# A change to a kernel

A Trainium2 kernel in raw Bass. Each change is traced through the code before it is run; then its result is given, and at the end why.

## The inputs

From the reference program:

~~~python
kernel_name = 'mk_decoder_preln_d1_seqx_r4_9ad3fe'
~~~

The reference program's inputs, by name, type and shape:

~~~text
x: float32 [16, 128, 256]
ctx_1024: float32 [16, 128, 256]
L0_attn_latent_w: float32 [256, 72]
L0_attn_latent_b: float32 [72]
L0_attn_Wd_w: float32 [16, 256, 72]
L0_attn_Wd_b: float32 [16, 72]
L0_attn_out_w: float32 [1152, 256]
L0_attn_out_b: float32 [256]
L0_xattn_w: float32 [1, 1, 256]
L0_xattn_u: float32 [1, 1, 256]
L0_ffn_router_w: float32 [8, 256]
L0_ffn_w_gate: float32 [8, 512, 256]
L0_ffn_w_up: float32 [8, 512, 256]
L0_ffn_w_down: float32 [8, 256, 512]
~~~

## The kernel

This version passes the check below. Parts that the changes do not touch are left out, as marked.

~~~python
import numpy as np
import concourse.bass as bass
from concourse import mybir
from contextlib import ExitStack
B, T, C = 16, 128, 256
H, L = 16, 72
NE, F = 8, 512
GB = 4
NG = B // GB
NU = NG * 16
EPS = 1e-5
TN = B * T
TW = 256
CAP = TN + TW
NT = (2 * TN + NE * (TW - 1)) // TW
PHASES = [-(-(2 * n - NE * (TW - 1)) // TW) for n in (TN * 3 // 4, TN * 7 // 8)] + [NT]
# ... lines 17 to 23 left out
UNITS = [(k, g, hq, b0 + b) for k, (g, hq, b0, nb) in enumerate(BLOCKS) for b in range(nb)]
LAST_UNIT = {k: n for n, (k, *_) in enumerate(UNITS)}
def phase(j):
    return sum(j >= z for z in PHASES)
def schedule():
# ... lines 29 to 69 left out
    def transposed(kind, g, b0, nb):
        for k in range(2):
            yield from tr_turn()
            emit("tx", kind, g, b0, nb, k)
# ... lines 74 to 217 left out
    def turn(n, k=1):
        for _ in range(k):
            now[0] += 1
            credit[0] = min(credit[0] + st["share"], st["share"] + 0.1)
            for i, parts_ in enumerate(beside):
# ... lines 223 to 230 left out
    def finish(n, until):
        st["rush"] = True
        while not until():
            assert any(p and p[0][0] <= n for p in beside)
            for i, parts_ in enumerate(beside):
# ... lines 236 to 242 left out
    st.update(rush=False, quick=False)
    q_steps = {}
    for k in range(1, len(BLOCKS)):
        a, b = max(0, LAST_UNIT.get(k - 2, 0)), LAST_UNIT[k - 1] - 1
        for m, j in enumerate(range(0, 4, GB // BLOCKS[k][3])):
            q_steps.setdefault(min(b, a + m), []).append((k, j))
    waiting, loaded = [], [False]
    def load_w(j, k):
        if j < NT:
            if phase(j) in planned:
                emit("lw", j, k)
# ... lines 254 to 288 left out
    st.update(quick=True, pace=PACE_TILES, share=SHARE_TILES, gap=GAP_TILES)
# ... lines 290 to 322 left out
        emit("up", j, 1)
        beside_turn(j + 3)
        split_w(j, 2)
        emit("sh", j, 1)
        beside_turn(j + 3)
        if j:
            emit("dn", j - 1)
        beside_turn(j + 3)
    emit("dn", NT - 1)
    return order
class Waits:
    def __init__(self, eng):
        self.eng, self.met = eng, {}
    def wait_ge(self, sem, value):
        if value > self.met.get(id(sem), 0):
            self.met[id(sem)] = value
            self.eng.wait_ge(sem, value)
def build(nc, x, ctxin, lw, lb, wd, wdb, ow, ob, xw, xu, rw, wf, out, xs, xd):
    fp32 = mybir.dt.float32
    f32r = mybir.dt.float32r
    i32 = mybir.dt.int32
    ALU = mybir.AluOpType
    ACT = mybir.ActivationFunctionType
    AX = mybir.AxisListType
    ORDER = schedule()
    place, total = {}, {}
# ... lines 349 to 354 stand in the diff
        return sum(s[0] == name for s in ORDER[:at])
    ctx = ExitStack()
    with ctx:
        def sb(name, shape, dt=fp32, stack=ctx):
            return stack.enter_context(nc.sbuf_tensor(name, shape, dt))
        def sem(name):
            return ctx.enter_context(nc.semaphore(name))
        X = sb("X", [128, B, C])
        XN = sb("XN", [128, GB, C])
        EX = sb("EX", [128, GB, C])
        WK = [sb(f"WK{i}", [128, GB, C]) for i in range(2)]
        arena = sb("arena", [128, 3072])
# ... lines 367 to 373 stand in the diff
        Mr = sb("Mr", [128, GB, NE], f32r)
        SL = sb("SL", [128, NG, 2, GB], i32)
        PI = sb("PI", [1, 2 * NT], i32)
        TKS = sb("TKS", [128, NG, 2, GB, 2])
        TK = sb("TK", [128, NT, 2, 2])
        with ExitStack() as s0:
# ... lines 380 to 386 stand in the diff
        KT = [sb(f"KT{i}", [L, 512], fp32, s1) for i in range(2)]
        V = [sb(f"V{i}", [128, 2, GB, L], f32r, s1) for i in range(2)]
        Vf = sb("Vf", [128, GB, L], fp32, s1)
        qT = [sb(f"qT{i}", [L, 4, 512], fp32, s1) for i in range(2)]
        Ow = sb("Ow", [L, 2, H, C], f32r, s1)
        Lw = sb("Lw", [128, 2, 2, L], f32r, s1)
        obr = sb("obr", [1, 2, C], f32r, s1)
        onr = sb("onr", [1, 128], f32r, s1)
        EB = [sb(f"EB{i}", [128, 4, 128], fp32, s1) for i in range(2)]
        PT = sb("PT", [128, 2, 512], f32r, s1)
        ZT = sb("ZT", [L, 2, 512], f32r, s1)
        maskr = sb("maskr", [128, 4, 128], f32r, s1)
        identr = sb("identr", [128, 128], f32r, s1)
        s1.close()
        xnTs = [xnTa, xnTb]
        WF = [sb(f"WF{i}", [128, 2, 3072], f32r) for i in range(2)]
        WR = [arena, sb("WR1", [128, 3072])]
        XG = [cxa[:, 512 * i:512 * i + 512].rearrange("p (a c) -> p a c", a=2) for i in range(NX)]
        GT = [sb(f"GT{i}", [128, 2, 2, TW], f32r) for i in range(2)]
        SG = [sb(f"SG{i}", [128, 512]) for i in range(2)]
        HF = [sb(f"HF{i}", [128, 512]) for i in range(2)]
        HR = [sb(f"HR{i}", [128, 2, 4, TW], f32r) for i in range(2)]
        Y = [sb(f"Y{i}", [128, 2, C]) for i in range(2)]
        P = [ctx.enter_context(nc.psum_tensor(f"P{i}", [128, 512], fp32)) for i in range(6)]
        PO = ctx.enter_context(nc.psum_tensor("PO", [128, 2, 512], fp32))
        QB, SB, PTB, YB, TR = P[0], [P[1], P[2]], P[3], P[4], P[5]
# ... lines 413 to 434 left out
        ew = piece(2)
        rwf = piece(16)
        rt = piece(14 * 32).rearrange("p (n b e) -> p n b e", n=14, e=NE)
        io = piece(32).rearrange("p (b e) -> p b e", e=NE)
        ios = piece(32).rearrange("p (b e) -> p b e", e=NE)
        obf = piece(256)
        RUN = piece(NE)
        ecap = piece(NE)
        jio = piece(NT)
        big = piece(NT * NE).rearrange("p (j e) -> p j e", e=NE)
        big2 = piece(NT * NE).rearrange("p (j e) -> p j e", e=NE)
        pl = piece(16 * NE).rearrange("p (n e) -> p n e", e=NE)
        pj = piece(8 * NT).rearrange("p (n j) -> p n j", j=NT)
        assert off[0] <= 1794
        rWd = arena[:, 0:2304].rearrange("p (k h l) -> p k h l", k=2, h=H)
        rOw = raw[:, :].rearrange("p (h c) -> p h c", h=H)
        rLw = arena[:, 2304:2304 + 2 * L].rearrange("p (k l) -> p k l", k=2)
        mf = EX[:, 0:2, :].rearrange("p a (b s) -> p (a b) s", s=128)
        ut_f = EX[:, 2, 0:128]
        pad = EX[:, 3, 0:144].rearrange("p (a c) -> p a c", c=2)
        xv = x.rearrange("b t c -> t b c")
        cv = ctxin.rearrange("b t c -> t b c")
        ov = out.rearrange("b t c -> t b c")
        outr = out.rearrange("b t c -> (b t) c")
        ep, ev, FA, FB, FC = (arena[:, 518 * i:518 * i + 517] for i in range(5))
        cu, cw = cxa[:, 1024:1536], cxa[:, 1536:2048]
        epv = ep[:, 0:516].rearrange("p (b j) -> p b j", j=129)[:, :, 1:129]
        evv = ev[:, 0:516].rearrange("p (b j) -> p b j", j=129)[:, :, 1:129]
        cuv, cwv = (a[:, 0:512].rearrange("p (b j) -> p b j", j=128) for a in (cu, cw))
        trv = TR[:, :].rearrange("p (b j) -> p b j", j=128)
        def fwd(a):
            return a[:, 0:516].rearrange("p (b j) -> p b j", j=129)[:, :, 0:128]
        def bwd(a):
            return a[:, 1:517].rearrange("p (b j) -> p b j", j=129)[:, :, 1:129]
        s_x = [sem(f"x_loaded{g}") for g in range(NG)]
        s_small, s_wd, s_ow, s_ctx = sem("small_loaded"), sem("wd_loaded"), sem("ow_loaded"), sem("ctx_loaded")
        s_fill = sem("padding_filled")
        s_cpool, s_cact, s_cdve = sem("pool_constants"), sem("act_constants"), sem("dve_constants")
# ... lines 473 to 479 stand in the diff
        s_q, s_qt = sem("queries"), sem("queries_ready")
        s_S, s_max, s_exp, s_rcp, s_prob = sem("scores"), sem("row_max"), sem("exps"), sem("row_rcp"), sem("probs")
        s_T, s_pthi, s_ptlo = sem("probs_transposed"), sem("pt_hi"), sem("pt_lo")
        s_Y, s_zthi, s_ztlo = sem("mixed"), sem("zt_hi"), sem("zt_lo")
        s_O, s_add = sem("projected"), sem("x1_added")
        s_w1, s_wexp, s_evv, s_wcu, s_wcw = sem("ctx_transposed"), sem("ek"), sem("ekv"), sem("cur_k"), sem("cur_kv")
        s_scan, s_wsum, s_wrcp, s_wb, s_wk = sem("scans"), sem("wkv_sums"), sem("wkv_rcp"), sem("wkv_transposed"), sem("wkv_ready")
        s_nr, s_sig, s_ex, s_x2p, s_x2d = sem("half_rstd"), sem("gate"), sem("gated"), sem("x2_by_pool"), sem("x2_by_dve")
        s_lg, s_lgc, s_r2, s_rexp, s_rank, s_run, s_slot, s_wgt = (sem(n) for n in (
            "logits", "logits_copied", "choices", "gate_exps", "ranks", "run_counts", "slots", "weights"))
        s_pe_, s_pr = sem("plan_experts"), sem("plan_rows")
        s_xd = [sem(f"xd_stored{i}") for i in range(5)]
        s_sc = [sem(f"slots_scattered{i}") for i in range(5)]
        s_out = [sem(f"x2_stored{i}") for i in range(5)]
        s_tk = [sem(f"tokens_loaded{i}") for i in range(4)]
        s_wf = [[sem(f"w_loaded{i}_{k}") for k in range(3)] for i in range(2)]
        s_xg = [sem(f"rows_gathered{i}") for i in range(NX)]
        s_whi, s_wlo = [sem(f"w_hi{k}") for k in range(3)], [sem(f"w_lo{k}") for k in range(3)]
        s_tg, s_gthi, s_gtlo = sem("rows_transposed"), sem("gt_hi"), sem("gt_lo")
        s_up, s_silu, s_h, s_hrhi, s_hrlo = sem("gate_up"), sem("silu"), sem("hidden"), sem("hr_hi"), sem("hr_lo")
# ... lines 500 to 507 stand in the diff
        bn_count, sig_before, heads = {}, {}, {}
        q_heads = 0
        x2_count = {"p": 0, "d": 0}
        x2_at = {}
        for at, s in enumerate(ORDER):
            name, a = s[0], s[1:]
# ... lines 514 to 520 stand in the diff
                last = (s_vf, nth(*s))
            elif name == "w1":
                last = (s_evv, nth(*s))
            elif name == "wb":
                last = (s_wk, nth(*s))
            elif name == "lgc":
                last = (s_lgc, nth(*s))
            elif name == "r3":
                last = (s_run, nth(*s))
            elif name == "q":
                q_heads += GB // BLOCKS[a[0]][3]
                heads[s] = q_heads
            elif name == "x2":
                who = "d" if a[3] else "p"
                x2_count[who] += 1
                x2_at[a[0], a[2]] = (s_x2d if a[3] else s_x2p, x2_count[who])
            elif name == "nmb":
                xn_free[a[0], a[1], a[2]] = last_xn
# ... lines 539 to 546 stand in the diff
            return 1 + max(n for n, u in enumerate(UNITS) if u[1] == g)
        def q_upto(g):
            return max(nth(*s) for s in heads if BLOCKS[s[1]][0] == g)
        def sync_program(e):
            sp = Waits(e)
            x_load = lambda g: e.dma_start(X[:, GB * g:GB * g + GB, :], xv[:, GB * g:GB * g + GB, :]).then_inc(s_x[g], 16)
            x_load(0)
            for dst, src in ((lbc[0:L, :], lb.rearrange("(l a) -> l a", a=1)),
                             (lbb, lb.rearrange("(a l) -> a l", a=1).broadcast_to([128, L])),
                             (wdb_s[0:L, :], wdb), (xws, xw), (xus, xu), (rwf, rw),
                             (obf[0:1, :], ob.rearrange("(a c) -> a c", a=1)), (rLw, lw)):
                e.dma_start(dst, src).then_inc(s_small, 16)
            e.dma_start(rWd, wd).then_inc(s_wd, 16)
            e.dma_start(rOw, ow).then_inc(s_ow, 16)
            for g in range(1, NG):
                x_load(g)
            sp.wait_ge(s_padset, 2)
            for k in range(2):
                e.dma_start(xs.rearrange("(a p r) c -> a p (r c)", a=2, p=128)[k], EX[:, 3, 0:144]).then_inc(s_fill, 16)
            sp.wait_ge(s_rowset, 1)
            e.dma_start(xd[TN:TN + 1, :], WK[0][0:1, 0, :]).then_inc(s_fill, 16)
            def load_ctx(g):
                if g == 0:
                    sp.wait_ge(s_owhi, 4)
                    sp.wait_ge(s_owlo, 4)
                else:
# ... lines 573 to 583 left out
            def load_w(j, k):
# ... lines 585 to 595 left out
                v = e.value_load(PI[0:1, j:j + 1], min_val=0, max_val=NE - 1)
                e.dma_start(WR[i][:, a:b], wf[bass.ds(v, 1), :, a:b].rearrange("a p n -> (a p) n")).then_inc(s_wf[i][k], 16)
            def load_tk(j):
# ... lines 599 to 604 left out
                v = e.value_load(PI[0:1, NT + j:NT + j + 1], min_val=0, max_val=NE * CAP - TW)
                e.dma_start(TK[:, j, :, :], xs[bass.ds(v, TW), :].rearrange("(p a) c -> p a c", a=2)).then_inc(s_tk[j % 4], 16)
            for name, *a in ORDER:
# ... lines 608 to 611 left out
                elif name == "xd":
                    store_xn(*a)
                elif name == "lw":
                    load_w(*a)
                elif name == "ltk":
                    load_tk(*a)
            sp.wait_ge(s_acc, 32 * NT)
            for i in range(5):
                sp.wait_ge(s_sc[i], SCATTERS[i])
                sp.wait_ge(s_out[i], 16)
                sp.wait_ge(s_xd[i], 16)
        def tensor_program(e):
            pe = Waits(e)
            def mm3(o, lt, rt_, start, stop, skip=False):
                for n, (a, b) in enumerate(((0, 0), (0, 1), (1, 0))):
                    r = e.matmul(o, lt(a), rt_(b), start=start and n == 0, stop=stop and n == 2, skip_group_check=skip)
                return r
            def tr_wait(*s):
                if tr_free[s]:
                    pe.wait_ge(*tr_free[s])
            def transpose_xn(kind, g, b0, nb, k):
                pe.wait_ge(s_xn, 2 * nth("xn", kind, g, b0, nb - 2))
                pe.wait_ge(s_cpool, POOLC["ident"])
                tr_wait("tx", kind, g, b0, nb, k)
                for b in range(b0, b0 + nb):
                    p = e.transpose(TR[:, 128 * b:128 * b + 128], XN[:, b, 128 * k:128 * k + 128], ident[:, :])
# ... lines 638 to 644 stand in the diff
                for k in range(2):
                    p = mm3(TR[0:L, :], lambda a: Lw[:, a, k, :], lambda a: xnT[:, a, k, :], k == 0, k == 1)
                p.then_inc(s_kt, 1)
            def values(g, h):
                xnT = xnTs[g % 2]
                if h == 0:
                    tr_wait("va", g, h)
                for b in (2 * h, 2 * h + 1):
                    for k in range(2):
                        p = mm3(TR[:, L * b:L * b + L], lambda a: xnT[:, a, k, 128 * b:128 * b + 128],
                                lambda a: Lw[:, a, k, :], k == 0, k == 1)
                p.then_inc(s_va, 1)
            def queries(k, j0, alt):
                g, hq, b0, nb = BLOCKS[k]
# ... lines 659 to 665 stand in the diff
                c = slice(128 * b0, 128 * b0 + W)
                for m, j in enumerate(range(j0, j0 + GB // nb)):
                    for k_ in range(2):
                        p = mm3(Q[0:L, W * m:W * m + W], lambda a: Wd[:, a, k_, 4 * hq + j, :], lambda a: xnT[:, a, k_, c], k_ == 0, k_ == 1)
                p.then_inc(s_q, 1)
            def scores(n):
                kb, g, hq, b = UNITS[n]
                i, S, k_ = kb % 2, SB[n % 2], KT[g % 2]
                c = 128 * (b - BLOCKS[kb][2])
                pe.wait_ge(s_cact, ACTC["mask"])
                pe.wait_ge(s_exp, 4 * (n - 1))
                e.matmul(S[:, :], identr[:, :], maskr[:, :, :].rearrange("p a b -> p (a b)"), start=True, stop=False, skip_group_check=True)
                pe.wait_ge(s_qt, q_done(kb))
                pe.wait_ge(s_kth, nth("kt", g))
                for j in range(4):
                    p = e.matmul(S[:, 128 * j:128 * j + 128], qT[i][:, j, c:c + 128], k_[:, 128 * b:128 * b + 128],
                                 start=False, stop=True, skip_group_check=True)
                p.then_inc(s_S, 1)
            def transpose_probs(n):
                pe.wait_ge(s_prob, n + 1)
                pe.wait_ge(s_ptlo, n)
                for j in range(4):
                    p = e.transpose(PTB[:, 128 * j:128 * j + 128], EB[n % 2][:, j, :], ident[:, :])
                p.then_inc(s_T, 1)
            def mix(n):
                _, g, hq, b = UNITS[n]
# ... lines 692 to 696 left out
                pe.wait_ge(s_ztlo, n)
                mm3(YB[0:L, :], lambda a: v[:, a, b, :], lambda a: PT[:, a, :], True, True).then_inc(s_Y, 1)
            def project(n):
                k, g, hq, b = UNITS[n]
                o = PO[:, b // 2, 256 * (b % 2):256 * (b % 2) + 256]
                if hq == 0:
                    pe.wait_ge(s_cdve, DVEC["ob"])
                    pe.wait_ge(s_add, before("add", ORDER.index(("O", n))))
                    for a in range(2):
                        e.matmul(o, onr[:, :], obr[:, a, :], start=a == 0 and b % 2 == 0, stop=False, skip_group_check=True)
                pe.wait_ge(s_ztlo, n + 1)
                pe.wait_ge(s_owlo, hq + 1)
                for j in range(4):
                    p = mm3(o, lambda a: ZT[:, a, 128 * j:128 * j + 128], lambda a: Ow[:, a, 4 * hq + j, :], False, j == 3, skip=True)
                p.then_inc(s_O, 1)
            def transpose_ctx(g, k):
                pe.wait_ge(s_ctx, 16 * (g + 1))
                tr_wait("w1", g, k)
                for b in range(GB):
                    p = e.transpose(TR[:, 128 * b:128 * b + 128], CX[:, b, 128 * k:128 * k + 128], ident[:, :])
                p.then_inc(s_w1, 1)
            def transpose_wkv(g, k):
                pe.wait_ge(s_wsum, 5 * nth("wa", g, k))
                tr_wait("wb", g, k)
                for b in range(GB):
                    p = e.transpose(TR[:, 128 * b:128 * b + 128], cwv[:, b, :], ident[:, :])
# ... lines 723 to 734 stand in the diff
                pe.wait_ge(s_cact, ACTC["onem"])
                tr_wait("r3", g, b0, nb)
                e.matmul(TR[:, 0:NE * nb], Utr[:, :], Mr[:, 0:nb, :].rearrange("p b e -> p (b e)"), start=True, stop=False, skip_group_check=True)
                for b in range(1, nb + 1):
                    for b_ in range(b):
                        z = b == nb and b_ == b - 1
                        p = e.matmul(TR[:, NE * b:NE * b + NE], onem[:, :], Mr[:, b_, :], start=False, stop=z, skip_group_check=True)
                p.then_inc(s_rank, 1)
            def transpose_rows(j):
                pe.wait_ge(s_xg[j % NX], 32 * (j // NX + 1))
                if j:
                    pe.wait_ge(s_gtlo, j)
                else:
                    pe.wait_ge(s_ztlo, NU)
                for k in range(2):
                    for a in range(2):
                        p = e.transpose(TG[:, 256 * k + 128 * a:256 * k + 128 * a + 128], XG[j % NX][:, a, 128 * k:128 * k + 128], ident[:, :])
                p.then_inc(s_tg, 1)
            def gate_up(j, n):
                w, x_ = WF[j % 2], GT[j % 2]
                gate = w[:, :, 0:1024].rearrange("p a (k f) -> p a k f", k=2)
                up = w[:, :, 1024:2048].rearrange("p a (k f) -> p a k f", k=2)
                u = 2 * j + n
                pe.wait_ge(s_gtlo, j + 1)
                if u < 2:
# ... lines 760 to 763 left out
                for bank, m, k0 in ((GP[n], gate, 0), (UP[n], up, 1)):
                    pe.wait_ge(s_wlo[k0], j + 1)
                    for q in range(2):
                        fc = 2 * n + q
                        for k in range(2):
                            p = mm3(bank[:, TW * q:TW * q + TW], lambda a: m[:, a, k, 128 * fc:128 * fc + 128], lambda a: x_[:, a, k, :], k == 0, k == 1)
                    p.then_inc(s_up, 1)
            def down(j):
# ... lines 772 to 778 left out
                for a_ in range(2):
                    for fc in range(4):
                        p = mm3(O[:, C * a_:C * a_ + C], lambda a: HR[j % 2][:, a, fc, 128 * a_:128 * a_ + 128], lambda a: dn[:, a, fc, :], fc == 0, fc == 3)
                p.then_inc(s_dn, 1)
            for name, *a in ORDER:
                if name == "tx":
# ... lines 785 to 788 left out
                    values(*a)
                elif name == "q":
                    queries(*a)
                elif name == "S":
                    scores(*a)
                elif name == "T":
                    transpose_probs(*a)
                elif name == "Y":
                    mix(*a)
                elif name == "O":
                    project(*a)
                elif name == "w1":
                    transpose_ctx(*a)
                elif name == "wb":
                    transpose_wkv(*a)
                elif name == "lg":
                    logits(*a)
                elif name == "r3":
                    ranks(*a)
                elif name == "tg":
                    transpose_rows(*a)
                elif name == "up":
                    gate_up(*a)
                elif name == "dn":
                    down(*a)
        def scalar_program(e):
# ... lines 815 to 821 stand in the diff
            e.activation(maskr[:, :, :], mf, ACT.Copy).then_inc(s_cact, 1)
            ac.wait_ge(s_cpool, POOLC["ut"])
            e.activation(Utr[:, :], ut_f, ACT.Copy).then_inc(s_cact, 1)
            ac.wait_ge(s_cpool, POOLC["ones"])
            e.activation(onem[:, :], XN[:, 0, 0:128], ACT.Copy).then_inc(s_cact, 1)
            e.activation(onr[:, :], XN[0:1, 0, 0:128], ACT.Copy).then_inc(s_cact, 1)
            e.activation(obr[:, 0, :], obf[0:1, :], ACT.Copy).then_inc(s_cact, 1)
            e.activation(ew, xws, ACT.Exp).then_inc(s_cact, 1)
            e.activation(xus, xus, ACT.Exp).then_inc(s_cact, 1)
            ac.wait_ge(s_wd, 16)
            e.activation(Wd[:, 0], rWd, ACT.Copy, scale=0.25).then_inc(s_cact, 1)
            def normalise(kind, g, b0, q):
                nb = 4 if kind == 1 or g < NG - 1 else 2
                mvy = (rs1[:, GB * g:GB * g + GB] if kind == 1 else rs2)
                ac.wait_ge(s_nmb, nth("nmb", kind, g, b0, nb))
                prior = xn_free[kind, g, b0]
                if prior:
                    ac.wait_ge(s_tx, nth("tx", *prior, 1))
                    if prior[0] == 3:
                        ac.wait_ge(s_xd[prior[1] + prior[2] // 2], 16)
                else:
                    ac.wait_ge(s_cact, ACTC["onr"])
                for b in (q, q + 1):
# ... lines 845 to 859 stand in the diff
                    ac.wait_ge(s_Y, last_of(g - 2))
            def copy_keys(g):
                ac.wait_ge(s_kt, nth("kt", g))
                kv_free(g)
                e.activation(KT[g % 2][:, :], TR[0:L, :], ACT.Identity, bias=lbc[0:L, :]).then_inc(s_kth, 1)
            def values_hi(g):
                ac.wait_ge(s_vf, nth("vb", g))
                kv_free(g)
                e.activation(V[g % 2][:, 0], Vf[:, :, :], ACT.Copy).then_inc(s_vhi, 1)
            def ow_hi(h):
                ac.wait_ge(s_ow, 16)
                e.activation(Ow[:, 0, 4 * h:4 * h + 4, :], rOw[:, 4 * h:4 * h + 4, :], ACT.Copy).then_inc(s_owhi, 1)
            def copy_queries(k, j0, alt):
                g, hq, b0, nb = BLOCKS[k]
                W, Q = 128 * nb, YB if alt else QB
                ac.wait_ge(s_q, nth("q", k, j0, alt))
                ac.wait_ge(s_cdve, DVEC["wdb"])
                if k >= 2:
                    ac.wait_ge(s_S, LAST_UNIT[k - 2] + 1)
                for m, j in enumerate(range(j0, j0 + GB // nb)):
                    h = 4 * hq + j
                    e.activation(qT[k % 2][:, j, 0:W], Q[0:L, W * m:W * m + W], ACT.Identity, bias=wdb_s[0:L, h:h + 1]).then_inc(s_qt, 1)
            def exps(n):
                S, i = SB[n % 2], n % 2
                ac.wait_ge(s_max, n + 1)
                ac.wait_ge(s_T, n - 1)
                for j in range(4):
                    e.activation(EB[i][:, j, :], S[:, 128 * j:128 * j + 128], ACT.Exp, bias=NM[i][:, j:j + 1], accum_out=SM[i][:, j:j + 1]).then_inc(s_exp, 1)
            def probs_hi(n):
                ac.wait_ge(s_T, n + 1)
                ac.wait_ge(s_Y, n)
                e.activation(PT[:, 0, :], PTB[:, :], ACT.Copy).then_inc(s_pthi, 1)
            def mixed_hi(n):
                ac.wait_ge(s_Y, n + 1)
                ac.wait_ge(s_O, n)
                e.activation(ZT[:, 0, :], YB[0:L, :], ACT.Copy).then_inc(s_zthi, 1)
# ... lines 896 to 903 left out
            def ctx_cur(g, k):
                ac.wait_ge(s_wexp, nth("w2", g, k))
                ac.wait_ge(s_cact, ACTC["eu"])
                e.activation(cuv, epv, ACT.Copy, scale=xus[:, k:k + 1]).then_inc(s_wcu, 1)
            def ctx_cur_v(g, k):
                ac.wait_ge(s_evv, nth("w4", g, k))
                e.activation(cwv, evv, ACT.Copy, scale=xus[:, k:k + 1]).then_inc(s_wcw, 1)
            def wkv_out(g, k):
# ... lines 912 to 915 left out
                e.activation(WK[g % 2][:, :, 128 * k:128 * k + 128], trv, ACT.Copy, scale=0.5).then_inc(s_wk, 1)
            def gate(g, b0, b):
# ... lines 918 to 920 left out
                ac.wait_ge(s_cact, ACTC["ut"])
# ... lines 922 to 930 left out
            def w_hi(j, k):
# ... lines 932 to 939 left out
                e.activation(WF[i][:, 0, a:b], WR[i][:, a:b], ACT.Copy).then_inc(s_whi[k], 1)
            def rows_hi(j):
                ac.wait_ge(s_tg, j + 1)
                ac.wait_ge(s_up, 4 * (j - 1))
                e.activation(GT[j % 2][:, 0, :, :], TG[:, :].rearrange("p (k t) -> p k t", k=2), ACT.Copy).then_inc(s_gthi, 1)
# ... lines 945 to 949 left out
            def hidden_hi(j, n):
                ac.wait_ge(s_h, 2 * j + n + 1)
                ac.wait_ge(s_dn, j - 1)
                e.activation(HR[j % 2][:, 0, 2 * n:2 * n + 2, :], HF[n][:, :].rearrange("p (f t) -> p f t", f=2), ACT.Copy).then_inc(s_hrhi, 1)
            def weigh(j):
# ... lines 955 to 958 left out
                for a_ in range(2):
                    e.activation(Y[j % 2][:, a_, :], PO[:, j % 2, C * a_:C * a_ + C], ACT.Copy, scale=TK[:, j, a_, 1:2]).then_inc(s_y, 1)
            for name, *a in ORDER:
                if name == "xn":
                    normalise(*a)
                elif name == "tx":
                    xt_hi(*a)
# ... lines 966 to 998 left out
                    hidden_hi(*a)
                elif name == "dn":
                    weigh(*a)
        def rsqrt(e, done, v, y, n, finish):
            done(e.tensor_scalar(y.bitcast(i32), v.bitcast(i32), -0.5, 1597463007.0, ALU.mult, ALU.add))
            done(e.tensor_scalar(v, v, -0.5, None, ALU.mult))
            for i in range(3):
                done(e.tensor_tensor(tt[:, 0:n], y, y, ALU.mult))
                done(e.tensor_tensor(tt[:, 0:n], tt[:, 0:n], v, ALU.mult))
                done(e.tensor_scalar(tt[:, 0:n], tt[:, 0:n], 1.5, None, ALU.add))
                r = e.tensor_tensor(y, tt[:, 0:n], y, ALU.mult)
                if i < 2:
                    done(r)
            r.then_inc(finish, 1)
        def vector_program(e):
            ve_ = Waits(e)
            own = [0]
            def mark(i):
                own[0] += 1
                i.then_inc(s_vown, 1)
                return own[0]
            def done(i):
                ve_.wait_ge(s_vown, mark(i))
            def sub_lo(o, src, hi):
                return e.tensor_tensor(o, src, hi.bitcast(fp32), ALU.subtract)
# ... lines 1024 to 1031 stand in the diff
            ve_.wait_ge(s_cpool, POOLC["iota"])
            e.tensor_copy(ios, io.bitcast(i32)).then_inc(s_cdve, 1)
            ve_.wait_ge(s_cpool, IDX)
            e.tensor_copy(ecap, pl[:, 0, :].bitcast(i32)).then_inc(s_cdve, 1)
            e.tensor_copy(jio, pj[:, 0, :].bitcast(i32)).then_inc(s_cdve, 1)
            e.tensor_copy(RUN, pl[:, 0, :].bitcast(i32)).then_inc(s_cdve, 1)
            ve_.wait_ge(s_cact, ACTC["wd"])
            flat = lambda a: a.rearrange("p k h l -> p (k h l)")
            e.scalar_tensor_tensor(out=flat(Wd[:, 1]), in0=flat(rWd), scalar=0.25, in1=flat(Wd[:, 0].bitcast(fp32)),
                                   op0=ALU.mult, op1=ALU.subtract).then_inc(s_cdve, 1)
            def bn(kind, g, b0, q):
                if kind == 1:
                    ve_.wait_ge(s_x[g], 16)
                elif kind == 2:
                    ve_.wait_ge(s_add, nth("add", g, b0, 4 if g < NG - 1 else 2))
                else:
                    ve_.wait_ge(*x2_at[g, b0 + q])
                for b in (q, q + 1):
                    e.bn_stats(st[:, b, :], X[:, GB * g + b0 + b, :]).then_inc(s_bn, 1)
            def aggregate(kind, g, b0, nb, quick):
                mv, y = (mv1[:, GB * g:GB * g + GB, :], rs1[:, GB * g:GB * g + GB]) if kind == 1 else (mv2, rs2)
                n = nth("agg", kind, g, b0, nb, quick)
                ve_.wait_ge(s_bn, 2 * nth("bn", kind, g, b0, nb - 2))
                if kind > 1:
                    ve_.wait_ge(s_xn, 2 * before("xn", ORDER.index(("agg", kind, g, b0, nb, quick))))
                for b in range(nb):
                    t = mark(e.bn_aggr(mv[:, b, :], st[:, b, :]))
                ve_.wait_ge(s_vown, t)
                ve_.wait_ge(s_rstd, n - 1)
                e.tensor_scalar(ve[:, 0:nb], mv[:, 0:nb, 1], EPS, None, ALU.add).then_inc(s_ve, 1)
                if quick:
                    ve_.wait_ge(s_ve, n)
                    rsqrt(e, done, ve[:, 0:nb], y[:, 0:nb], nb, s_rstd)
            def agg_count(kind, g, b0, nb):
                return max(v for s, v in place.items() if s[0] == "agg" and s[1:5] == (kind, g, b0, nb))
            def shift(kind, g, b0, nb):
                mv, y = (mv1[:, GB * g:GB * g + GB, :], rs1[:, GB * g:GB * g + GB]) if kind == 1 else (mv2, rs2)
                ve_.wait_ge(s_rstd, agg_count(kind, g, b0, nb))
# ... lines 1070 to 1079 stand in the diff
                e.tensor_tensor(Vf[:, :, :], TR[:, 0:GB * L].rearrange("p (b l) -> p b l", b=GB),
                                lbb.unsqueeze(1).broadcast_to([128, GB, L]), ALU.add).then_inc(s_vf, 1)
                ve_.wait_ge(s_vhi, n)
                sub_lo(V[g % 2][:, 1], Vf[:, :, :], V[g % 2][:, 0]).then_inc(s_vlo, 1)
            def ow_lo(h):
                ve_.wait_ge(s_owhi, h + 1)
                sub_lo(Ow[:, 1, 4 * h:4 * h + 4, :], rOw[:, 4 * h:4 * h + 4, :], Ow[:, 0, 4 * h:4 * h + 4, :]).then_inc(s_owlo, 1)
            def row_max(n):
                ve_.wait_ge(s_S, n + 1)
                ve_.wait_ge(s_exp, 4 * (n - 1))
                e.tensor_reduce(NM[n % 2], SB[n % 2][:, :].rearrange("p (h s) -> p h s", h=4), AX.X, ALU.max, negate=True).then_inc(s_max, 1)
            def row_rcp(n):
                ve_.wait_ge(s_exp, 4 * (n + 1))
                e.reciprocal(SM[n % 2], SM[n % 2]).then_inc(s_rcp, 1)
            def probs_lo(n):
                ve_.wait_ge(s_pthi, n + 1)
                sub_lo(PT[:, 1, :], PTB[:, :], PT[:, 0, :]).then_inc(s_ptlo, 1)
            def mixed_lo(n):
                ve_.wait_ge(s_zthi, n + 1)
                sub_lo(ZT[:, 1, :], YB[0:L, :], ZT[:, 0, :]).then_inc(s_ztlo, 1)
            def add_x1(g, b0, nb):
                v = X[:, GB * g + b0:GB * g + b0 + nb, :].rearrange("p (a b) c -> p a (b c)", b=2)
                ve_.wait_ge(s_O, 1 + max(n for n, u in enumerate(UNITS) if u[1] == g and b0 <= u[3] < b0 + nb))
                e.tensor_tensor(v, PO[:, b0 // 2:(b0 + nb) // 2, :], v, ALU.add).then_inc(s_add, 1)
            def ctx_kv(g, k):
                ve_.wait_ge(s_wexp, nth("w1", g, k))
                e.tensor_tensor(evv, trv, epv, ALU.mult).then_inc(s_evv, 1)
            def scan(g, k, i, n):
# ... lines 1108 to 1111 left out
                src, dst = (ep, ep, ev, ev)[i], (FA, FB, FC, FA)[i]
                if i % 2:
                    r = e.tensor_tensor_scan(dst[:, ::-1], D0[:, k, ::-1], src[:, ::-1], 0.0, ALU.mult, ALU.add)
                else:
                    r = e.tensor_tensor_scan(dst, D0[:, k, :], src, 0.0, ALU.mult, ALU.add)
# ... lines 1117 to 1135 left out
            def copy_logits(g, b0, nb):
                ve_.wait_ge(s_lg, nth("lg", g, b0, nb, nb - 2))
                e.tensor_copy(rt[:, 6, 0:nb, :], TR[:, NE * b0:NE * (b0 + nb)].rearrange("p (b e) -> p b e", e=NE)).then_inc(s_lgc, 1)
# ... lines 1139 to 1143 left out
            def bc(a, nb):
                return a.unsqueeze(2).broadcast_to([128, nb, NE])
            def bc2(a, nb):
                return a.unsqueeze(3).broadcast_to([128, 2, nb, NE])
            def twice(a, nb):
                return a.unsqueeze(1).broadcast_to([128, 2, nb, NE])
            def first_max(nb, sc, m, i, oh, a1, key):
                io_ = ios[:, 0:nb, :]
                done(e.tensor_reduce(m, sc, AX.X, ALU.max))
                done(e.tensor_tensor(a1, sc, bc(m, nb), ALU.is_lt))
                done(e.scalar_tensor_tensor(out=key, in0=a1, scalar=float(NE), in1=io_, op0=ALU.mult, op1=ALU.add))
                done(e.tensor_reduce(i, key, AX.X, ALU.min))
                return e.tensor_tensor(oh, io_, bc(i, nb), ALU.is_equal)
            def choose_first(g, b0, nb):
# ... lines 1158 to 1160 left out
                ve_.wait_ge(s_cdve, DVEC["run"])
# ... lines 1162 to 1173 left out
            def slots(g, b0, nb):
# ... lines 1175 to 1179 left out
                run = RUN.unsqueeze(1).broadcast_to([128, nb, NE])
# ... lines 1181 to 1183 left out
                done(e.tensor_tensor(key, TR[:, 0:NE * nb].rearrange("p (b e) -> p b e", e=NE), run, ALU.add))
                e.tensor_tensor(RUN, RUN, TR[:, NE * nb:NE * nb + NE], ALU.add).then_inc(s_run, 1)
# ... lines 1186 to 1198 left out
            def plan_counts(i):
# ... lines 1200 to 1203 left out
                done(e.scalar_tensor_tensor(out=nf, in0=RUN[0:1, :], scalar=float(TW - 1) if second else 0.0, in1=ecap[0:1, :],
# ... lines 1205 to 1211 left out
            def plan_tiles(i):
                j0, n, nf, tl, te, one, first, m, v, eid, rs, un, tmp = plan_views(i)
                second = i == 2
                cmp, sel, jb = big[0:1, 0:n, :], big2[0:1, 0:n, :], jio[0:1, 0:n]
# ... lines 1216 to 1218 left out
                if not second:
# ... lines 1220 to 1224 left out
                    done(e.tensor_tensor(first[:, 1:NE], first[:, 1:NE], m[:, 0:NE - 1], ALU.subtract))
                done(e.scalar_tensor_tensor(out=v, in0=v, scalar=float(TW), in1=ecap[0:1, :], op0=ALU.mult, op1=ALU.add))
                done(e.tensor_tensor(cmp, te.unsqueeze(1).broadcast_to([1, n, NE]), jb.unsqueeze(2).broadcast_to([1, n, NE]), ALU.is_le))
                done(e.tensor_reduce(eid, cmp, AX.X, ALU.add))
                done(e.tensor_scalar(un, eid, float(NE), None, ALU.is_ge))
                done(e.tensor_scalar(eid, eid, float(NE - 1), None, ALU.min))
                e.tensor_copy(PI[0:1, j0:j0 + n], eid).then_inc(s_pe_, 1)
                done(e.tensor_tensor(cmp, ios[0:1, 0, :].unsqueeze(1).broadcast_to([1, n, NE]), eid.unsqueeze(2).broadcast_to([1, n, NE]), ALU.is_equal))
                done(e.tensor_tensor(sel, cmp, v.unsqueeze(1).broadcast_to([1, n, NE]), ALU.mult))
                done(e.tensor_reduce(rs, sel, AX.X, ALU.add))
                done(e.scalar_tensor_tensor(out=rs, in0=jb, scalar=float(TW), in1=rs, op0=ALU.mult, op1=ALU.add))
                done(e.tensor_scalar(tmp, rs, -1.0, RUN[0:1, NE - 1:NE], ALU.mult, ALU.add))
# ... lines 1237 to 1239 left out
            def w_lo(j, k):
                i, (a, b) = j % 2, PARTS[k]
                ve_.wait_ge(s_whi[k], j + 1)
                sub_lo(WF[i][:, 1, a:b], WR[i][:, a:b], WF[i][:, 0, a:b]).then_inc(s_wlo[k], 1)
            def rows_lo(j):
                o = GT[j % 2]
                ve_.wait_ge(s_gthi, j + 1)
                sub_lo(o[:, 1, :, :], TG[:, :].rearrange("p (k t) -> p k t", k=2), o[:, 0, :, :]).then_inc(s_gtlo, 1)
# ... lines 1248 to 1253 left out
            def hidden_lo(j, n):
                r = HR[j % 2][:, :, 2 * n:2 * n + 2, :]
                ve_.wait_ge(s_hrhi, 2 * j + n + 1)
                sub_lo(r[:, 1], HF[n][:, :].rearrange("p (f t) -> p f t", f=2), r[:, 0]).then_inc(s_hrlo, 1)
            for s in ORDER:
# ... lines 1259 to 1265 left out
                elif name == "tx":
                    xt_lo(*a)
# ... lines 1268 to 1311 left out
        def gpsimd_program(e):
# ... lines 1313 to 1324 left out
            e.iota(io.bitcast(i32), pattern=[[0, GB], [1, NE]], base=0, channel_multiplier=0).then_inc(s_cpool, 1)
# ... lines 1326 to 1331 left out
            e.iota(pl[:, 0, :].bitcast(i32), pattern=[[CAP, NE]], base=0, channel_multiplier=0).then_inc(s_cpool, 1)
# ... lines 1333 to 1337 left out
            def zero_arena():
                po.wait_ge(s_cact, ACTC["wd"])
                po.wait_ge(s_cdve, DVEC["wd"])
                e.memset(arena[:, :], 0.0).then_inc(s_zero, 1)
                po.wait_ge(s_zero, 1)
                po.wait_ge(s_cact, ACTC["ew"])
                for k in range(2):
                    d = e.tensor_scalar(D0[:, k, :], arena[:, 0:517], ew[:, k:k + 1], None, ALU.add)
# ... lines 1346 to 1459 left out
def _lay(inputs):
    g = {k: np.asarray(v) for k, v in inputs.items()}
    wg = g["L0_ffn_w_gate"].transpose(0, 2, 1).reshape(NE, 2, 128, F).transpose(0, 2, 1, 3).reshape(NE, 128, 2 * F)
    wu = g["L0_ffn_w_up"].transpose(0, 2, 1).reshape(NE, 2, 128, F).transpose(0, 2, 1, 3).reshape(NE, 128, 2 * F)
    wn = g["L0_ffn_w_down"].transpose(0, 2, 1).reshape(NE, 4, 128, C).transpose(0, 2, 1, 3).reshape(NE, 128, 4 * C)
    a = {
        "x": g["x"], "ctxin": g["ctx_1024"],
        "lw": g["L0_attn_latent_w"].reshape(2, 128, L).transpose(1, 0, 2),
        "lb": g["L0_attn_latent_b"],
        "wd": g["L0_attn_Wd_w"].reshape(H, 2, 128, L).transpose(2, 1, 0, 3),
        "wdb": g["L0_attn_Wd_b"].T,
        "ow": g["L0_attn_out_w"].reshape(H, L, C).transpose(1, 0, 2),
        "ob": g["L0_attn_out_b"],
        "xw": g["L0_xattn_w"].reshape(2, 128).T,
        "xu": g["L0_xattn_u"].reshape(2, 128).T,
        "rw": g["L0_ffn_router_w"].T.reshape(2, 128, NE).transpose(1, 0, 2).reshape(128, 2 * NE),
# ... lines 1476 to 1478 left out
def kernel(**inputs):
    import concourse.bacc as bacc
    from concourse.bass_utils import run_bass_kernel_spmd as run
# ... lines 1482 to 1485 left out
    xs = nc.dram_tensor("xs", (NE * CAP, 2), mybir.dt.float32, kind="Internal").ap()
    xd = nc.dram_tensor("xd", (TN + 1, C), mybir.dt.float32, kind="Internal").ap()
    build(nc, **args, out=out, xs=xs, xd=xd)
    r = run(nc, [arrays], core_ids=[0])
    return r.results[0]["out"]
~~~

## The check

Each version is built for the chip and then run in the instruction-level simulator with its race detector on. The run must end, and the outputs must be finite and agree with the reference within bounds. A version can fail by a data race, a semaphore race, a deadlock, NaN or inf, wrong values, a read of memory that it has not written, or a refusal by the build. The simulator fills memory that was never written with NaN and refuses most reads of bytes that still belong to an earlier tile.

## Change 1, to the kernel above

~~~diff
--- before.py
+++ after.py
@@ -349,6 +349,8 @@
     for s in ORDER:
         total[s[0]] = total.get(s[0], 0) + 1
         place[s] = total[s[0]]
+    def xt_count(*s):
+        return sum(z[0] == "tx" and z[1] == s[1] and place[z] <= place[s] for z in place)
     def nth(*s):
         return place[s]
     def before(name, at):
@@ -367,7 +369,6 @@
         D0 = sb("D0", [128, 2, 517])
         ident = sb("ident", [128, 128])
         small = sb("small", [128, 1794])
-        rwr = sb("rwr", [128, 2, 2, NE], f32r)
         xnTb = sb("xnTb", [128, 2, 2, 512], f32r)
         Utr = sb("Utr", [128, 128], f32r)
         onem = sb("onem", [128, 128], f32r)
@@ -380,7 +381,7 @@
             raw = sb("raw", [L, H * C], fp32, s0)
         cxa = sb("cxa", [128, 2048])
         CX = cxa[:, 0:1024].rearrange("p (b c) -> p b c", b=GB)
-        XT3 = sb("XT3", [128, 2, 2, 512], f32r)
+        XT3 = sb("XT3", [128, 2, 512])
         s1 = ExitStack()
         xnTa = sb("xnTa", [128, 2, 2, 512], f32r, s1)
         Wd = sb("Wd", [128, 2, 2, H, L], f32r, s1)
@@ -473,7 +474,7 @@
         s_zero, s_d0, s_padset, s_rowset = sem("arena_zeroed"), sem("d0_filled"), sem("padding_set"), sem("zero_row_set")
         s_vown, s_gown = sem("dve_own"), sem("pool_own")
         s_bn, s_ve, s_rstd, s_nmb, s_xn = sem("bn_done"), sem("var_ready"), sem("rstd_ready"), sem("shift_ready"), sem("xn_ready")
-        s_tx, s_txhi, s_txlo = sem("xn_transposed"), sem("xt_hi"), sem("xt_lo")
+        s_tx, s_txhi, s_txlo, s_xt3 = sem("xn_transposed"), sem("xt_hi"), sem("xt_lo"), sem("xt3_ready")
         s_kt, s_kth = sem("keys"), sem("keys_ready")
         s_va, s_vf, s_vhi, s_vlo = sem("values"), sem("values_biased"), sem("values_hi"), sem("values_lo")
         s_owhi, s_owlo = sem("ow_hi"), sem("ow_lo")
@@ -500,8 +501,8 @@
         s_dn, s_y, s_acc = sem("down"), sem("y_ready"), sem("y_added")
         POOLC = {n: i + 1 for i, n in enumerate(("ident", "mask", "iota", "ut", "ones"))}
         IDX = len(POOLC) + NG + 2
-        ACTC = {n: i + 1 for i, n in enumerate(("lw", "rw", "identr", "mask", "ut", "onem", "onr", "ob", "ew", "eu", "wd"))}
-        DVEC = {n: i + 1 for i, n in enumerate(("lw", "rw", "ob", "wdb", "ios", "ecap", "jio", "run", "wd"))}
+        ACTC = {n: i + 1 for i, n in enumerate(("lw", "identr", "mask", "ut", "onem", "onr", "ob", "ew", "eu", "wd"))}
+        DVEC = {n: i + 1 for i, n in enumerate(("lw", "ob", "wdb", "ios", "ecap", "jio", "run", "wd"))}
         N_SMALL = 8 * 16
         tr_free, last = {}, None
         xn_free, last_xn = {}, None
@@ -514,7 +515,7 @@
             if name in ("tx", "kt", "w1", "wb", "r3") or (name == "va" and a[1] == 0) or (name == "lg" and a[3] == 0):
                 tr_free[s] = last
             if name == "tx":
-                last = (s_txlo, nth(*s))
+                last = (s_txlo if a[0] == 1 else s_xt3, xt_count(*s))
             elif name == "kt":
                 last = (s_kth, nth(*s))
             elif name == "vb":
@@ -539,8 +540,6 @@
                 last_xn = a
             elif name == "nr":
                 sig_before[s] = before("sig", at)
-        def xt_done(kind, g, b0, nb):
-            return nth("tx", kind, g, b0, nb, 1)
         def q_done(k):
             return max(v for s, v in heads.items() if s[1] == k)
         def last_of(g):
@@ -638,7 +637,7 @@
                 p.then_inc(s_tx, 1)
             def keys(g):
                 xnT = xnTs[g % 2]
-                pe.wait_ge(s_txlo, xt_done(1, g, 0, GB))
+                pe.wait_ge(s_txlo, xt_count("tx", 1, g, 0, GB, 1))
                 pe.wait_ge(s_cact, ACTC["lw"])
                 pe.wait_ge(s_cdve, DVEC["lw"])
                 tr_wait("kt", g)
@@ -659,7 +658,7 @@
                 W, xnT, Q = 128 * nb, xnTs[g % 2], YB if alt else QB
                 pe.wait_ge(s_cact, ACTC["wd"])
                 pe.wait_ge(s_cdve, DVEC["wd"])
-                pe.wait_ge(s_txlo, xt_done(1, g, 0, GB))
+                pe.wait_ge(s_txlo, xt_count("tx", 1, g, 0, GB, 1))
                 same = [v for s, v in heads.items() if s[3] == alt and v < heads["q", k, j0, alt]]
                 if same:
                     pe.wait_ge(s_qt, max(same))
@@ -723,12 +722,11 @@
                 p.then_inc(s_wb, 1)
             def logits(g, b0, nb, q):
                 if q == 0:
-                    pe.wait_ge(s_txlo, xt_done(3, g, b0, nb))
-                    pe.wait_ge(s_cdve, DVEC["rw"])
+                    pe.wait_ge(s_xt3, xt_count("tx", 3, g, b0, nb, 1))
                     tr_wait("lg", g, b0, nb, q)
                 for b in (b0 + q, b0 + q + 1):
                     for k in range(2):
-                        p = mm3(TR[:, NE * b:NE * b + NE], lambda a: XT3[:, a, k, 128 * b:128 * b + 128], lambda a: rwr[:, a, k, :], k == 0, k == 1)
+                        p = e.matmul(TR[:, NE * b:NE * b + NE], XT3[:, k, 128 * b:128 * b + 128], rwf[:, NE * k:NE * k + NE], start=k == 0, stop=k == 1)
                 p.then_inc(s_lg, 1)
             def ranks(g, b0, nb):
                 pe.wait_ge(s_r2, nth("r2", g, b0, nb))
@@ -815,7 +813,6 @@
             ac = Waits(e)
             ac.wait_ge(s_small, N_SMALL)
             e.activation(Lw[:, 0], rLw, ACT.Copy).then_inc(s_cact, 1)
-            e.activation(rwr[:, 0], rwf.rearrange("p (k e) -> p k e", k=2), ACT.Copy).then_inc(s_cact, 1)
             ac.wait_ge(s_cpool, POOLC["ident"])
             e.activation(identr[:, :], ident[:, :], ACT.Copy).then_inc(s_cact, 1)
             ac.wait_ge(s_cpool, POOLC["mask"])
@@ -845,15 +842,16 @@
                     e.activation(XN[:, b0 + b, :], X[:, GB * g + b0 + b, :], ACT.Identity, bias=nm[:, b:b + 1], scale=mvy[:, b:b + 1]).then_inc(s_xn, 1)
             def xt_hi(kind, g, b0, nb, k):
                 c = slice(128 * b0, 128 * (b0 + nb))
-                dst = xnTs[g % 2] if kind == 1 else XT3
                 ac.wait_ge(s_tx, nth("tx", kind, g, b0, nb, k))
-                if kind == 1 and g >= 2:
-                    ac.wait_ge(s_q, q_upto(g - 2))
-                if kind == 3:
+                if kind == 1:
+                    if g >= 2:
+                        ac.wait_ge(s_q, q_upto(g - 2))
+                    e.activation(xnTs[g % 2][:, 0, k, c], TR[:, c], ACT.Copy).then_inc(s_txhi, 1)
+                else:
                     ac.wait_ge(s_lg, before("lg", ORDER.index(("tx", kind, g, b0, nb, k))))
                     ac.wait_ge(s_owhi, 4)
                     ac.wait_ge(s_owlo, 4)
-                e.activation(dst[:, 0, k, c], TR[:, c], ACT.Copy).then_inc(s_txhi, 1)
+                    e.activation(XT3[:, k, c], TR[:, c], ACT.Copy).then_inc(s_xt3, 1)
             def kv_free(g):
                 if g >= 2:
                     ac.wait_ge(s_S, last_of(g - 2))
@@ -1024,8 +1022,6 @@
             ve_.wait_ge(s_small, N_SMALL)
             ve_.wait_ge(s_cact, ACTC["lw"])
             sub_lo(Lw[:, 1], rLw, Lw[:, 0]).then_inc(s_cdve, 1)
-            ve_.wait_ge(s_cact, ACTC["rw"])
-            sub_lo(rwr[:, 1], rwf.rearrange("p (k e) -> p k e", k=2), rwr[:, 0]).then_inc(s_cdve, 1)
             ve_.wait_ge(s_cact, ACTC["ob"])
             sub_lo(obr[:, 1, :], obf[0:1, :], obr[:, 0, :]).then_inc(s_cdve, 1)
             e.tensor_scalar(wdb_s[0:L, :], wdb_s[0:L, :], 0.25, None, ALU.mult).then_inc(s_cdve, 1)
@@ -1070,10 +1066,11 @@
                 ve_.wait_ge(s_xn, 2 * before("xn", ORDER.index(("nmb", kind, g, b0, nb))))
                 e.scalar_tensor_tensor(out=nm[:, 0:nb], in0=mv[:, 0:nb, 0], scalar=-1.0, in1=y[:, 0:nb], op0=ALU.mult, op1=ALU.mult).then_inc(s_nmb, 1)
             def xt_lo(kind, g, b0, nb, k):
-                c = slice(128 * b0, 128 * (b0 + nb))
-                dst = xnTs[g % 2] if kind == 1 else XT3
-                ve_.wait_ge(s_txhi, nth("tx", kind, g, b0, nb, k))
-                sub_lo(dst[:, 1, k, c], TR[:, c], dst[:, 0, k, c]).then_inc(s_txlo, 1)
+                if kind == 1:
+                    c = slice(128 * b0, 128 * (b0 + nb))
+                    dst = xnTs[g % 2]
+                    ve_.wait_ge(s_txhi, xt_count("tx", kind, g, b0, nb, k))
+                    sub_lo(dst[:, 1, k, c], TR[:, c], dst[:, 0, k, c]).then_inc(s_txlo, 1)
             def values_lo(g):
                 n = nth("vb", g)
                 ve_.wait_ge(s_va, 2 * n)
~~~

### Trace

1. Hunks in order.
- `xt_count(*s)` is added. It counts the "tx" steps of one kind up to a place.
- `rwr` is removed (128 bytes per partition).
- `XT3` goes from `[128, 2, 2, 512]` f32r to `[128, 2, 512]` fp32.
- Semaphore `s_xt3` is added.
- "rw" leaves `ACTC` and `DVEC`.
- `tr_free` after a "tx" uses `s_txlo` or `s_xt3` with `xt_count`.
- `xt_done` is removed. `keys` and `queries` wait on `xt_count("tx", 1, ...)`.
- `logits` becomes plain fp32 matmuls of `XT3` against `rwf`, waiting on `s_xt3`.
- ScalarE and VectorE lose their `rwr` writes.
- `xt_hi` splits by kind, and `xt_lo` acts for kind 1 only.

2. Do the new counts match the increments? `place[s]` holds the running number per step name. `xt_count` filters on `z[0] == "tx"` and `z[1] == s[1]`, the kind. The first kind-1 pair gives 1 and 2. Take kind-1 steps numbered 1 to 4, kind-3 steps 5 and 6, and kind-1 steps 7 and 8 as an example. The last kind-1 step then has `nth` = 8 and `xt_count` = 6. `s_txhi` and `s_txlo` are each incremented once per kind-1 step, so 6 is right. `s_xt3` is at 2 after the kind-3 pair, also right. `s_tx` is still incremented for every kind and waited with `nth`. The counts agree for kinds 1 and 3. Whether another kind is transposed is in left-out lines.

3. Do the constant numbers match? ScalarE now does Lw 1, identr 2, maskr 3, Utr 4, onem 5, onr 6, obr 7, ew 8, xus 9, Wd 10. The tuple lists ten names in that order. VectorE does Lw low 1, obr low 2, wdb 3, ios 4, ecap 5, jio 6, RUN 7, Wd low 8. Its tuple matches too. Printed waits name only surviving keys.

4. Is the logits matmul legal and ordered? Both operands are fp32, K is 128, M is 128 and N is 8, and the output is 8 fp32 columns of TR. `scores` already multiplies fp32 `qT` by fp32 `KT`. `rwf` is laid out k-major by the host reshape to `(128, 2 * NE)`, so `rwf[:, NE * k:NE * k + NE]` is the right half. Its DMA increments `s_small`. ScalarE waits `N_SMALL` before anything, and PE waits on ScalarE's `s_xt3`, so the load is ordered before the read. For each b, `start` at k = 0 clears bits of the bank and k = 1 adds to its own columns. Finished columns keep their data, as the Trainium skill's PSUM page states that only bits are cleared. No fault there.

5. TR release: after a kind-3 transpose only ScalarE reads TR, and `s_xt3` is attached to that read, so the next TR writer waits on the last reader. Rewriting XT3 waits `s_lg` for all earlier logits. Closed.

6. The changed size of `XT3` moves what follows it. The allocations are `raw = sb("raw", [L, H * C], fp32, s0)`, released when `s0` closes, then `cxa`, `XT3`, then `xnTa` in `s1`. `raw` takes 16 × 256 × 4 = 16384 bytes per partition. `cxa` takes 2048 × 4 = 8192. The old `XT3` took 2 × 2 × 512 × 4 = 8192. Together these made 16384, exactly the span of `raw`. The new `XT3` takes 2 × 512 × 4 = 4096, so `cxa` and `XT3` end at 12288.

7. Does `xnTa` now begin inside `raw`? Space released by `s0` is plainly reused: `load_ctx(0)` waits `s_owhi` 4 and `s_owlo` 4 before filling `CX`, and the kind-3 branch waits the same two before writing `XT3`. Those waits guard the readers of `rOw`, the view of `raw`. With the next allocation following directly, `xnTa` starts at offset 12288 of the old `raw` span. Its first 4096 bytes, the `[:, 0, :, :]` high part, cover offsets 12288 to 16383. In `rOw` a head takes 256 × 4 = 1024 bytes, so these are heads 12 to 15 on partitions 0 to 71, the slice that `ow_hi(3)` and `ow_lo(3)` read.

8. What orders the first write of `xnTa` against `raw`? For g = 0, kind 1, `xt_hi` waits only `s_tx`, then runs `e.activation(xnTs[g % 2][:, 0, k, c], TR[:, c], ACT.Copy)`. There is no `s_ow`, `s_owhi` or `s_owlo` wait; the `s_owhi` and `s_owlo` waits stand only in the else branch. The `s_tx` chain goes back through `s_xn`, statistics and `s_x[0]`, plus constants, `s_small` and `s_wd`. The sync queue issues rOw after rWd, but the DMA page of the Trainium skill says that issue order on a queue does not order completion. A met `s_wd` therefore says nothing about `s_ow`.

9. Could `ow_hi(3)` and `ow_lo(3)` stand earlier in ORDER and close it? The ORDER lines that place them are left out. Their first consumer is `project`, which waits `s_owlo` for hq + 1, so `project` needs group 3 only for units with hq = 3. Keys of g = 0 and the queries of its first block come before any unit. For closure, VectorE's `ow_lo(3)` would also have to be ordered before ScalarE's first `xt_hi`, and whether a wait on that path does it depends on where the ow steps stand. On the printed lines, the rOw DMA write and VectorE's read of heads 12 to 15 are unordered with ScalarE's write of `xnTa`.

10. Consequences: either the DMA lands on the g = 0 transposes, or `ow_hi(3)` converts transposes as output weights. In the later phase, `WF` starts at the same base as `s1`, so its relation to the `s1` tensors is unchanged, and `raw` is long dead by then. The space total only falls, by 4096 + 128 bytes.

11. Weighing: counts, constants, matmul legality and TR release all hold. The shrunk `XT3` slides `xnTa` into the tail of `raw`, and that write has no wait against the load or its readers. The forecast is a data race in SBUF, met before wrong values could be compared. What remains uncertain is the unseen order of the ow steps and the allocator's placement.

Verdict before the run: it fails with a data race (chance of passing: 8 in 100).

### Result

The version failed with a data race.

~~~text
RaceCondition: Single-core race (core 0)
WRITE(xnTa) without proper synchronization with prior op WRITE(raw) that updates ow_loaded to 16, but this WRITE only waited on ow_loaded >= 0. The prior op is SDMA packets on HWDGE queue of SP (qSPDynamicHW) engines 0,1,2,3,4,5,6,7,8,9,10,11 (#10 on engine 0).
Prior Instruction I-62 :  SP DMACopy out=[dt.float32@raw_set:[[4096, 72], [1, 4096]]] in=[dt.float32@ow_set:[[4096, 72], [1, 4096]]] queue=qSPDynamicHW mode=Copy oob_is_err=True cce_op=AluOpType.bypass single_packet=False ant_dge_precooked=True  update:S[ow_loaded]+=16
Current Instruction I-8296 : ACT Activation wait:S[xn_transposed]>=1 out=[dt.float32r@xnTa_set:[[2048, 128], [1, 512]]] in=[dt.float32@P5_set:[[512, 128], [1, 512]], 0, 1, 0] func=ActivationFunctionType.Copy  update:S[xt_hi]++1
  F
~~~

## Trying a fix

Steps 6 to 8 found it: I-8296, the first `xnTa` write, waits `xn_transposed` 1, unordered with I-62, the `raw` load updating `ow_loaded` to 16. A 4096-byte spacer restores `xnTa`'s offset 16384; waiting for `ow_hi(3)` there would likely deadlock, since its step likely comes later.

~~~diff
--- before.py
+++ after.py
@@ -383,4 +383,5 @@
         CX = cxa[:, 0:1024].rearrange("p (b c) -> p b c", b=GB)
         XT3 = sb("XT3", [128, 2, 512])
+        sb("raw_tail", [128, 1024])
         s1 = ExitStack()
         xnTa = sb("xnTa", [128, 2, 2, 512], f32r, s1)
~~~

`cxa`, `XT3` and the spacer take 8192 + 4096 + 4096 = 16384 bytes, the span of `raw`, so `xnTa` and everything in `s1` start past it again. The total stays 128 bytes below the original, and the later tensors keep their old relation to `s1`. No count or wait moves, so no deadlock is added. The remaining risk is a second fault in the fp32 logits or the `s_xt3` counts, hidden so far by the early race; those were traced as sound. Chance of passing: 88 in 100.

The patched version passed the check.

The pass confirms that the spacer removes the overlap; the patched version was not run on a chip. It cures the fault, since no tensor of `s1` lies over `raw` any more. It gives up the 4096 bytes per partition that the smaller `XT3` freed and keeps the 128 of `rwr`. The remark that a wait for `ow_hi(3)` would likely deadlock rested on left-out ORDER lines, but the message supports it. Every `ow_hi` makes ScalarE wait `s_ow` 16, and I-8296 had waited only `ow_loaded >= 0`, so `ow_hi(3)` comes later on ScalarE itself. No run tested such a wait.

## Why change 1 failed

Bytes released by `s0` may be written only once the load of `raw` and its readers are done. For the load, the DMA page of the Trainium skill leaves that ordering to the completion semaphore. Before the change the low half `XT3[:, 1]` covered the last 4096 bytes: `xt_lo` wrote it after `s_txhi`, behind a kind-3 `xt_hi` that had waited `s_owhi` 4 and `s_owlo` 4.

The code gives no order between load and write on a chip either. Late data would corrupt the transposes, or the transposes would corrupt the output weights; not run.

The trace in hindsight. The forecast was right, and by the real cause. Steps 6 to 8 decided it and hold. The message settles the doubt in step 11 about the allocator's placement. It also shows the write unordered with the load, so wherever the ow steps stand, they did not order it.

Step 9 rested on left-out ORDER lines, and it is false that VectorE's read of heads 12 to 15 is unordered with ScalarE's first write of `xnTa`. By the message no `ow_hi` precedes that write on ScalarE, and `ow_lo(3)` waits for `ow_hi(3)`, so the read comes after the write. There the danger is overwritten weights; the race with the load stands. The spacer removes that overlap too. Step 2 left open whether a further kind is transposed; the patched version passed with the new counts as they stand.

To carry over. When a buffer allocated over released space changes size, add up in bytes where the next buffers now start, and check that each one's first write is ordered after the load and the readers of the old tensor beneath it.
